# A change to a kernel

A Trainium2 kernel in raw Bass. Each change is traced through the code before it is run; then its result is given, and at the end why.

## The inputs

The reference program's inputs, by name, type and shape:

~~~text
x: float32 [6250, 128]
src: int32 [200000]
dst: int32 [200000]
edge_type_200: int32 [200000]
L0_gnn_emb_rel: float32 [200, 128]
L0_gnn_loop_weight: float32 [128, 128]
L0_gnn_attn_fc_w: float32 [128, 384]
L0_gnn_attn_fc2_w: float32 [1, 128]
L1_gnn_rel_embed: float32 [200, 128]
L1_gnn_W_r1: float32 [128, 128]
L1_gnn_W_sl1: float32 [128, 128]
L1_gnn_W_el1: float32 [128, 128]
L1_gnn_W_r2: float32 [128, 128]
L1_gnn_W_sl2: float32 [128, 128]
L1_gnn_W_el2: float32 [128, 128]
~~~

## The kernel

This version passes the check below. Parts that the changes do not touch are left out, as marked.

~~~python
from contextlib import ExitStack, contextmanager
import concourse.bass as bass
from concourse import mybir
F32 = mybir.dt.float32
BF16 = mybir.dt.bfloat16
I32 = mybir.dt.int32
ALU = mybir.AluOpType
ACT = mybir.ActivationFunctionType
AX = mybir.AxisListType.X
P = 128
N, D, R, E = 6250, 128, 200, 200000
TN = 125
NT = N // TN
PAIRS = NT // 2
C = 34
HC = C // 2
WIN = C * P
SAMP = 32
EP = 125
EW = E // EP
NS = EW // SAMP
NBMAX = -(-E // WIN)
PADW = -(-(NBMAX * WIN + WIN) // P)
PAD = P * PADW
NODST = 16383.0
HW = 132
GRP = 4
NG = -(-C // GRP)
L0_LINKS = 35
G = 5
KG = N // G
GB = 128
NGB = -(-KG // GB)
KGP = NGB * GB
GC = 2
GRAN = SAMP
GW = GC * P // GRAN
ROWP = 32
BG = 50
BD = BG * G
NB = KG // BG
HI = NT
CW = G * HI
RG = 5
NAB = 5
LEAD = 2
SLOPE = (1.0 / 8.0 + 1.0 / 3.0) / 2.0
EPS = 1e-5
assert NB * BG == KG and KG * G == N and BD == 2 * TN and (BG // 2) % NAB == 0 and 2 * CW <= 512 and CW <= 256
assert EP * EW == E and NS * SAMP == EW and NT * TN == N and PAIRS * 2 == NT
class Chain:
    def __init__(self, eng, sem, passed):
        self.passed = passed
        self.eng, self.sem, self.base, self.count = eng, sem, 0, 0
    def link(self, ins):
        ins.then_inc(self.sem, 1)
        self.count += 1
        self.eng.wait_ge(self.sem, self.base + self.count)
    def link_alone(self, ins):
        self.link(ins)
        self.eng.nop().then_inc(self.passed, 1)
    @contextmanager
    def turns(self, turn, each, turns):
        outer = self.base + self.count
        self.base, self.count = outer + turn * each, 0
        yield
        assert self.count == each, (self.count, each)
        self.base, self.count = outer + turns * each, 0
def build(nc, x, src, dst, etype, emb_rel, loop_w, fc_w, fc2_w, rel_emb, W_r, W_sl, W_el, out):
    ctx = ExitStack()
    with ctx:
        def sb(name, shape, dt=F32):
            return ctx.enter_context(nc.sbuf_tensor(name, shape, dt))
        def sem(name):
            return ctx.enter_context(nc.semaphore(name))
        def dram(name, shape, dt):
            return nc.dram_tensor(name, shape, dt, kind="Internal").ap()
        srcp, dstp, etp = (dram(n, (E + PAD,), I32) for n in ("src_padded", "dst_padded", "etype_padded"))
        rec = dram("edge_records", (E // GRAN + ROWP, 2 * GRAN), F32)
        starts = dram("group_starts", (KGP + NGB,), F32)
        table = [dram("rows0", (N, HW), F32), dram("rows1", (N, D), F32), dram("rows2", (N, D), F32)]
        arena = sb("arena", [P, 27680])
        arena_at = [0]
        def carve(shape, dt=F32):
            n = 1
            for d_ in shape[1:]:
                n *= d_
            n = n if dt in (F32, I32) else n // 2
            v_ = arena[:, arena_at[0]:arena_at[0] + n]
            arena_at[0] += n
            assert arena_at[0] <= 27680
            if dt != F32:
                v_ = v_.bitcast(dt)
            names = "abcd"[:len(shape) - 1]
            if len(names) > 1:
                v_ = v_.rearrange("p (%s) -> p %s" % (" ".join(names), " ".join(names)), **dict(zip(names[1:], shape[2:])))
            return v_
        res = sb("res", [P, NT, D])
        ys = sb("ys", [P, NT, D])
# ... lines 100 to 107 left out
        niso = sb("niso", [P, NT])
        rows = carve([P, 2, C, HW])
        srcw = sb("srcw", [P, 2, C], I32)
        dstw = sb("dstw", [P, 2, C], I32)
# ... lines 112 to 119 left out
        wexp = sb("wexp", [P, C + 1])
        hot = carve([P, C, P])
        hotb = carve([P, C, P], BF16)
        hotT = carve([P, C, P], BF16)
        toh = carve([P, C, R], BF16)
        xs = carve([P, NT, HW])
        arena_at[0] = 0
        AT = carve([P, 2, HI, BD], BF16)
        hs = carve([P, 3, NT, D], BF16)
        ohm = carve([P, RG, GC, CW], BF16)
        ohl = carve([P, RG, GC, P], BF16)
        idx = carve([P, 2 * GC, KGP], BF16)
        idxf = carve([P, 2, 2 * GC, BG])
        x1r = carve([P, 2, 2, D])
        arena_at[0] = 0
        recw = carve([P, NGB, GW, 2 * GRAN])
        recc = carve([P, 2, 2, GW * GRAN])
        rem = carve([P, 5, D])
        gmax = sb("gmax", [P, NG])
        bmax = sb("bmax", [P, 1])
        mrun = sb("mrun", [P, 2])
        mold = sb("mold", [P, 4])
        bm = sb("bm", [P, 2])
        bmr = sb("bmr", [P, 2, 2])
        bm3 = sb("bm3", [P, 3, 2], BF16)
        look = sb("look", [P, C, 2])
        acc = sb("acc", [P, 2, HW])
        cacc = sb("cacc", [P, 2, R])
        sT = sb("sT", [P, BD])
        gst_i = sb("gst_i", [P, 2, NGB], I32)
        gstf = sb("gstf", [P, 2, NGB])
        gidx = sb("gidx", [P, GW, NGB], I32)
        kcol = sb("kcol", [P, NGB])
# ... lines 153 to 194 left out
        bank = [ctx.enter_context(nc.psum_tensor(f"bank{i}", [P, 512], F32)) for i in range(8)]
        S = {}
        def s(name):
            if name not in S:
                S[name] = sem(name)
            return S[name]
        for name in ("recs_ready rec_stored padr_ready ld_src deg_ready pre_ps rp_ready rpT rpT_ready gst_stored st_pad "
                     "gst_loaded gi_ready wT_ready wT_ps idx_done ok_ps ok_ready tri_ready ld_w loads_x ld_dst ld_next "
                     "out_stored pads edges iotas consts nb_ready v3_ready vrb_ready vsd emb_t rrow_ps part_ready cnt_ps "
                     "lowT low_ps low_in dve_seq dve_passed pool_passed act_passed pool_c x_ready xt_ready mx_done mt_done "
                     "bm_ready lk_ready d_ready w_ready oh_ready mask_ready wm_ready acc_ready c_ready cc_ready ct_ready "
                     "ctc_ready er_ready er_done st_out sp_passed ").split():
            s(name)
        win = [sem(f"win{p}") for p in range(2)]
        win_free = [sem(f"win_free{p}") for p in range(2)]
        gath = [[sem(f"gath{p}{j}") for j in range(2)] for p in range(2)]
        wgat = [sem(f"wgat{b}") for b in range(NGB)]
        dense = [{n: sem(f"{n}_d{k}") for n in ("oh", "built", "ev", "dn", "st", "ou", "split", "x1_free", "seq")}
                 | {"x1": [sem(f"x1_d{k}{q}") for q in range(2)]} for k in range(2)]
        lay = [{"hot_ready": dense[k]["oh"], "acc_ready": dense[k]["dn"], "s_ready": dense[k]["st"], "sT_ready": dense[k]["built"],
                "sTc_ready": dense[k]["ev"], "o_ready": dense[k]["ou"],
                "win": [sem(f"win_{k}{p}") for p in range(2)],
                "win_free": [sem(f"win_free_{k}{p}") for p in range(2)],
                "gath": [[sem(f"gath_{k}{p}{j}") for j in range(2)] for p in range(2)]} for k in range(2)]
        ph = [{n: sem(f"{n}_ph{k}") for n in ("nsrc", "staged", "tp", "xt", "mp", "nd", "stored")
               + (("var", "rs") if k < 2 else ())} for k in range(3)]
        block = ctx.enter_context(nc.Block())
        def windows(eng, nb):
            @contextmanager
            def loop():
                with eng.Fori(0, PAIRS) as i:
                    with eng.Fori(0, nb) as b:
                        yield i, b, i * nb + b
            return loop()
        def at(t, q, i):
            return t[:, bass.ds(2 * i + q, 1), :].rearrange("p a f -> p (a f)")
        def window_list(a, start):
            return a[bass.ds(start, WIN)].rearrange("(p c) -> p c", c=C)
        @block.sync
        def _(sp):
            sp.dma_start(dall[0:EP, 0:EW], dst.rearrange("(p e) -> p e", p=EP)).then_inc(s("ld_dst"), 16)
# ... lines 236 to 255 left out
            nb = sp.value_load(plan_i[0:1, NT:NT + 1], min_val=1, max_val=NBMAX)
            def load_windows(win, free, x1=False):
                with windows(sp, nb) as (i, b, n):
                    for p in range(2):
                        first = sp.value_load(plan_i[0:1, bass.ds(2 * i + p, 1)], min_val=0, max_val=E)
                        sp.wait_ge(free[p], n + 1)
                        for a, w in ((srcp, srcw), (dstp, dstw), (etp, etw)):
                            sp.dma_start(w[:, p, :], window_list(a, first + b * WIN)).then_inc(win[p], 16)
                        if x1:
                            sp.dma_start(x1r[0:TN, p, 0, :], table[1][bass.ds((2 * i + p) * TN, TN)]).then_inc(win[p], 16)
            load_windows(win, win_free)
            sp.wait_ge(s("st_pad"), 1)
            sp.dma_start(starts[KG:KGP + NGB].rearrange("(a n) -> a n", a=1), part[0:1, 0:KGP + NGB - KG]).then_inc(s("gst_stored"), 16)
            sp.wait_ge(s("rpT_ready"), 1)
            sp.dma_start(starts[0:KG].rearrange("(t g) -> t g", g=TN // G), sT[0:NT, 0:TN // G]).then_inc(s("gst_stored"), 16)
            sp.wait_ge(s("gst_stored"), 32)
            for j in range(2):
                sp.dma_start(gstf[:, j, :], starts[j:j + KGP].rearrange("(b p) -> p b", p=GB),
                             allow_slow_non_contiguous=True).then_inc(s("gst_loaded"), 16)
            sp.wait_ge(s("ok_ready"), 1)
            ok = sp.value_load(ok_i[0:1, 0:1], min_val=0, max_val=1)
            for k in range(2):
                sp.wait_ge(ph[k + 1]["nsrc"], NT)
                sp.dma_start(table[k + 1].rearrange("(t p) f -> p t f", p=TN), ys[0:TN, :, :]).then_inc(ph[k + 1]["stored"], 16)
                if k == 1:
                    sp.wait_ge(ph[1]["stored"], 16)
                    with sp.If(ok):
                        def load_x1(B, q, n):
                            sp.wait_ge(dense[1]["x1_free"], n + 1)
                            sp.dma_start(x1r[0:TN, q, :, :], table[1][bass.ds(B * BD, BD)].rearrange("(h p) f -> p h f", p=TN))\
                                .then_inc(dense[1]["x1"][q], 16)
                        with sp.Fori(0, NB // 2) as i:
                            for q in range(2):
                                load_x1(2 * i + q, q, 2 * i + q)
                        load_x1(NB - 1, 0, NB - 1)
                    with sp.Else():
                        load_windows(lay[k]["win"], lay[k]["win_free"], True)
                else:
                    with sp.If(ok):
                        sp.nop().then_inc(s("sp_passed"), 1)
                    with sp.Else():
                        load_windows(lay[k]["win"], lay[k]["win_free"])
            sp.wait_ge(s("st_out"), 1)
            sp.dma_start(out.rearrange("(t p) f -> p t f", p=TN), ys[0:TN, :, :]).then_inc(s("out_stored"), 16)
            sp.wait_ge(s("out_stored"), 16)
        @block.gpsimd
        def _(pool):
            pool.memset(padz[:, 0:PADW], 0).then_inc(s("pads"), 1)
            pool.memset(padz[:, PADW:2 * PADW], int(NODST)).then_inc(s("pads"), 1)
            pool.iota(iota_i[:], [[1, 256]], base=0, channel_multiplier=0).then_inc(s("iotas"), 1)
            pool.iota(thr_i[:], [[TN, NT + 1]], base=0, channel_multiplier=0).then_inc(s("iotas"), 1)
            pool.iota(kcol_i[:], [[CW * GB, NGB]], base=0, channel_multiplier=CW).then_inc(s("iotas"), 1)
            pool.iota(jw_i[:], [[WIN, NBMAX]], base=0, channel_multiplier=0).then_inc(s("iotas"), 1)
            pool.memset(ident[:], 0.0).then_inc(s("pool_c"), 1)
            pool.wait_ge(s("pool_c"), 1)
# ... lines 311 to 317 left out
            for p in range(2):
                pool.nop().then_inc(win_free[p], 1)
                for k in range(2):
                    pool.nop().then_inc(lay[k]["win_free"][p], 1)
            for k in range(3):
                pool.nop().then_inc(ph[k]["tp"], 2)
            def stage_rows(k, source):
                with pool.Fori(0, PAIRS) as i:
                    for q in range(2):
                        if k > 0:
                            pool.wait_ge(ph[k]["nsrc"], 2 * i + q + 1)
                        pool.wait_ge(ph[k]["tp"], 2 * i + q + 1)
                        pool.tensor_copy(stage[:, q, :], source[:, bass.ds(2 * i + q, 1), 0:D].rearrange("p a f -> p (a f)"))\
                            .then_inc(ph[k]["staged"], 1)
            pool.wait_ge(s("loads_x"), 16)
# ... lines 333 to 335 left out
            def gather(tab, width, stored, win, gath, n0, lists=48):
                pool.wait_ge(stored, 16)
                with windows(pool, nb) as (i, b, n):
                    for p in range(2):
                        pool.wait_ge(win[p], (n + 1) * lists)
                        pool.nop().then_inc(s("pool_passed"), 1)
                        for c in range(C):
                            pool.indirect_dma_start(
                                out=rows[:, p, c, 0:width], out_offset=None, in_=tab,
                                in_offset=bass.IndirectOffsetOnAxis(ap=srcw[:, p, c:c + 1], axis=0)
                            ).then_inc(gath[p][c // HC], 16)
# ... lines 347 to 349 left out
            for b in range(NGB):
                for j in range(GW):
                    pool.indirect_dma_start(
                        out=recw[:, b, j, :], out_offset=None, in_=rec,
                        in_offset=bass.IndirectOffsetOnAxis(ap=gidx[:, j, b:b + 1], axis=0)).then_inc(wgat[b], 16)
            pool.wait_ge(s("ok_ready"), 1)
            ok = pool.value_load(ok_i[0:1, 0:1], min_val=0, max_val=1)
            for k in range(2):
                with pool.If(ok):
                    pool.nop().then_inc(s("pool_passed"), 1)
                with pool.Else():
                    gather(table[k + 1], D, ph[k + 1]["stored"], lay[k]["win"], lay[k]["gath"], k + 1, 48 + 16 * k)
        @block.scalar
        def _(act):
# ... lines 364 to 373 left out
            def node_phase(k):
                with act.Fori(0, PAIRS) as i:
                    if k > 0:
                        for q in range(2):
                            act.wait_ge(ph[k]["nsrc"], 2 * i + q + 1)
                            act.wait_ge(ph[k]["tp"], 2 * i + q + 1)
                            act.activation(stage[:, q, :], at(ys, q, i), ACT.Copy).then_inc(ph[k]["staged"], 1)
                    for q in range(2):
                        act.wait_ge(ph[k]["tp"], 2 * i + q + 3)
                        act.activation(nT[:, q, :], bank[q][:, 0:P], ACT.Copy).then_inc(ph[k]["xt"], 1)
            node_phase(0)
            with windows(act, nb) as (i, b, n):
                for p in range(2):
                    t = 2 * n + p
# ... lines 388 to 398 left out
                    act.wait_ge(s("er_ready"), t + 1)
                    act.activation(erT[:, bass.ds((2 * i + p) * TN, TN)], bank[6][:, 0:TN], ACT.Copy).then_inc(s("er_done"), 1)
            act.wait_ge(ph[1]["var"], 2)
            act.activation(rstd[:], mv[:, :, 1], ACT.Sqrt, bias=epst[:, 0:1]).then_inc(ph[1]["rs"], 1)
            act.activation(norm[:], degs[:], ACT.Sqrt).then_inc(ph[1]["rs"], 1)
            node_phase(1)
            for b in range(NGB):
                act.wait_ge(s("wT_ps"), b + 1)
                act.activation(idx[:, :, b * GB:(b + 1) * GB], bank[4 + b % 2][:, :].rearrange("p (m g) -> p m g", g=GB), ACT.Copy)\
                    .then_inc(s("idx_done"), 1)
            act.wait_ge(s("ok_ready"), 1)
            ok = act.value_load(ok_i[0:1, 0:1], min_val=0, max_val=1)
            for k in range(2):
                if k == 1:
                    node_phase(2)
                with act.If(ok):
                    X = dense[k]
                    def block(B, q):
                        act.wait_ge(X["dn"], B + 1)
                        for m in range(BG // 2):
                            act.wait_ge(X["built"], B * BG + 2 * m + 2 + RG)
                            act.activation(AT[:, q, :, 2 * m * G:2 * m * G + 2 * G],
                                           bank[m % NAB][:, 0:2 * CW].rearrange("p (d h) -> p h d", h=HI), ACT.Copy).then_inc(X["ev"], 1)
                    with act.Fori(0, NB // 2) as i:
                        for q in range(2):
                            block(2 * i + q, q)
                    block(NB - 1, 0)
                with act.Else():
                    act.nop().then_inc(s("act_passed"), 1)
            act.wait_ge(ph[0]["var"], 1)
            act.activation(rstd[:], mv[:, :, 1], ACT.Sqrt, bias=epst[:, 0:1]).then_inc(ph[0]["rs"], 1)
        @block.tensor
        def _(pe):
            pe.wait_ge(s("consts"), 2)
            pe.wait_ge(s("part_ready"), 1)
            pe.matmul(bank[7][0:1, 0:NT + 2], ones[0:EP, 0:1], part[0:EP, :], start=True, stop=True).then_inc(s("cnt_ps"), 1)
            pe.wait_ge(s("ld_w"), 16 * 14)
            for j in range(3):
                m = pe.matmul(bank[4][:, j:j + 1], wfc[:, j * D:(j + 1) * D], w2[:, 0:1], start=True, stop=True)
            m.then_inc(s("v3_ready"), 1)
            pe.transpose(bank[5][:, 0:P], embr[:, 0, :], ident[:])
            pe.transpose(bank[5][:, P:R], embr[0:R - P, 1, :], ident[0:R - P, 0:R - P]).then_inc(s("emb_t"), 1)
            pe.wait_ge(s("vrb_ready"), 1)
            pe.matmul(bank[6][:, 0:R], vrb[:], embT[:], start=True, stop=True).then_inc(s("rrow_ps"), 1)
            def node_phase(k, rhs, width):
                with pe.Fori(0, PAIRS) as i:
                    for q in range(2):
                        pe.wait_ge(ph[k]["staged"], 2 * i + q + 1)
                        pe.transpose(bank[q][:, 0:P], stage[:, q, :], ident[:]).then_inc(ph[k]["tp"], 1)
                    for q in range(2):
                        pe.wait_ge(ph[k]["xt"], 2 * i + q + 1)
                        pe.wait_ge(ph[k]["nd"], 2 * i + q + 1)
                        pe.matmul(bank[2 + q][:, 0:width], nT[:, q, :], rhs, start=True, stop=True).then_inc(ph[k]["mp"], 1)
            pe.wait_ge(s("vsd"), 1)
            pe.wait_ge(s("loads_x"), 16)
# ... lines 454 to 456 left out
            pe.wait_ge(s("low_in"), 1)
            pe.matmul(bank[4][:, 256:257], ones[0:1, :], lows[0:1, 2:3], start=True, stop=True).then_inc(s("low_ps"), 1)
            pe.wait_ge(s("nb_ready"), 1)
            nb = pe.value_load(plan_i[0:1, NT:NT + 1], min_val=1, max_val=NBMAX)
            with windows(pe, nb) as (i, b, n):
                for p in range(2):
                    t = 2 * n + p
# ... lines 464 to 489 left out
                    pe.wait_ge(s("ctc_ready"), 2 * t + 2)
                    pe.matmul(bank[6][:, 0:P], relr[:, 0, :], cT[:, 0, :], start=True, stop=False)
                    pe.matmul(bank[6][:, 0:P], relr[0:R - P, 1, :], cT[0:R - P, 1, :], start=False, stop=True).then_inc(s("er_ready"), 1)
            pe.wait_ge(s("deg_ready"), 1)
            pe.matmul(bank[7][:, 0:NT], tri[0:TN, :], degt[0:TN, :], start=True, stop=True)
            pe.matmul(bank[7][:, 64:64 + NT], ones[0:TN, :], degt[0:TN, :], start=True, stop=True).then_inc(s("pre_ps"), 1)
            pe.wait_ge(s("rp_ready"), 1)
            pe.wait_ge(s("er_done"), nb * NT)
            pe.transpose(bank[6][:, 0:P], tmp[:, 0, :], ident[:]).then_inc(s("rpT"), 1)
            pe.wait_ge(s("ok_ps"), 1)
            pe.matmul(bank[6][0:1, 256:257], ones[:, 0:1], fin[:, 0:1], start=True, stop=True).then_inc(s("ok_ps"), 1)
            node_phase(1, wself[:, 0, :], 2 * D)
            for b in range(NGB):
# ... lines 503 to 511 left out
            for k in range(2):
                if k == 1:
                    node_phase(2, wself[:, 1, :], 2 * D)
                with pe.If(ok):
                    X = dense[k]
                    pe.wait_ge(ph[k + 1]["mp"], NT)
                    pe.wait_ge(ph[k + 1]["nd"], NT + 2)
                    def build(B, g):
                        m, half = g // 2, g % 2
                        pe.wait_ge(X["oh"], B * BG + g + 1)
                        if half == 0:
                            pe.wait_ge(X["ev"], B * (BG // 2) + m + 1)
                        for c in range(GC):
                            r = pe.matmul(bank[m % NAB][:, half * CW:(half + 1) * CW], ohl[:, g % RG, c, :], ohm[:, g % RG, c, :],
                                          start=(c == 0), stop=(c == GC - 1))
                        r.then_inc(X["built"], 1)
                    def product(B, q, h):
                        if h == 0:
                            pe.wait_ge(X["ev"], (B + 1) * (BG // 2) + NAB)
                        for j in range(3):
                            r = pe.matmul(bank[5 + q][:, 0:BD], hs[0:TN, j, h, :], AT[0:TN, q, h, :],
                                          start=(h == 0 and j == 0), stop=(h == HI - 1 and j == 2))
                        if h == HI - 1:
                            r.then_inc(X["dn"], 1)
                    def project(B):
                        pe.wait_ge(X["st"], B + 1)
                        for hh in range(2):
                            r = pe.matmul(bank[7][0:TN, hh * D:(hh + 1) * D], sT[:, hh * TN:(hh + 1) * TN], wr[:, k, :],
                                          start=True, stop=True)
                        r.then_inc(X["ou"], 1)
                    def block(B, q, before):
                        for g in range(BG + LEAD):
                            if g < BG:
                                build(B, g)
                            if g == 12 and before >= 2:
                                project(B - 2)
                            if g >= LEAD and before >= 1:
                                product(B - 1, 1 - q, g - LEAD)
                    block(0, 0, 0)
                    pe.wait_ge(X["split"], 1)
                    block(1, 1, 1)
                    with pe.Fori(1, NB // 2) as i:
                        for q in range(2):
                            block(2 * i + q, q, 2)
                    block(NB - 1, 0, 2)
                    for h in range(HI):
                        product(NB - 1, 0, h)
                    project(NB - 2)
                    project(NB - 1)
                with pe.Else():
                    L = lay[k]
                    with windows(pe, nb) as (i, b, n):
                        for p in range(2):
                            t = 2 * n + p
                            for c in range(C):
                                if c % HC == 0:
                                    pe.wait_ge(L["gath"][p][c // HC], (n + 1) * (16 * HC))
                                pe.wait_ge(L["hot_ready"], t * C + c + 1)
                                m = pe.matmul(bank[3 + p][:, 0:D], hot[:, c, :], rows[:, p, c, 0:D], start=(c == 0), stop=(c == C - 1))
                            m.then_inc(L["acc_ready"], 1)
                            pe.wait_ge(L["s_ready"], t + 1)
                            pe.transpose(bank[5][:, 0:P], agg[:], ident[:]).then_inc(L["sT_ready"], 1)
                            pe.wait_ge(L["sTc_ready"], t + 1)
                            pe.matmul(bank[6][0:TN, 0:D], sT[:, 0:TN], wr[:, k, :], start=True, stop=True).then_inc(L["o_ready"], 1)
        @block.vector
        def _(v):
            ch = Chain(v, s("dve_seq"), s("dve_passed"))
# ... lines 579 to 652 left out
            for k in range(3):
                v.nop().then_inc(ph[k]["nd"], 2)
            v.nop().then_inc(s("mx_done"), 2)
            v.nop().then_inc(s("mt_done"), 2)
            with v.Fori(0, PAIRS) as i:
                for q in range(2):
# ... lines 659 to 673 left out
            LINKS = 2 * L0_LINKS
            with windows(v, nb) as (i, b, n), ch.turns(n, LINKS, nb * PAIRS):
                for p in range(2):
# ... lines 677 to 689 left out
                    def reduce_group(g):
                        w = min(GRP, C - g * GRP)
                        v.wait_ge(s("xt_ready"), t * NG + g + 1)
                        return v.tensor_reduce(gmax[:, g:g + 1], bank[g % 2][:, 0:w * P], AX, ALU.max).then_inc(s("mx_done"), 1)
                    for g in range(NG):
                        for c in range(g * GRP, min(C, g * GRP + GRP)):
# ... lines 696 to 704 left out
                    def max_of(o, top):
                        link(v.scalar_tensor_tensor(mold[:, 2:3], top, low[:, 1:2], bt, ALU.add, ALU.add))
                        link(v.scalar_tensor_tensor(o, mold[:, 2:3], 0.01, mold[:, 2:3], ALU.mult, ALU.max))
# ... lines 708 to 710 left out
                    max_of(bm[:, 1:2], mrun[:, p:p + 1])
                    v.nop().then_inc(s("dve_passed"), 1)
                    link(v.tensor_copy(bm[:, 0:1], bt))
                    link(v.tensor_copy(bm3[:, 0, :], bm[:]))
# ... lines 715 to 740 left out
                    v.wait_ge(s("acc_ready"), t + 1)
                    v.nop().then_inc(win_free[p], 1)
                    link(v.tensor_tensor(fin[:, 0:1], wexp[:, C:C + 1], first, ALU.mult))
                    link(v.scalar_tensor_tensor(acc[:, p, 0:D + 2], acc[:, p, 0:D + 2], fin[:, 0:1], bank[3][:, 0:D + 2], ALU.mult, ALU.add))
# ... lines 745 to 762 left out
                    link_alone(v.tensor_copy(at(mv, p, i), fin[:, 6:8]))
            v.nop().then_inc(ph[1]["var"], 2)
            v.nop().then_inc(s("deg_ready"), 1)
            v.memset(part[0:1, :], float(E)).then_inc(s("st_pad"), 1)
            v.wait_ge(s("pre_ps"), 1)
# ... lines 768 to 787 left out
            def layer_norm(k):
                v.wait_ge(ph[k]["rs"], 2 if k == 1 else 1)
                if k == 1:
                    v.reciprocal(norm[:], norm[:])
                link_alone(v.reciprocal(rstd[:], rstd[:]))
                with v.Fori(0, PAIRS) as i:
                    for q in range(2):
                        tl = bass.ds(2 * i + q, 1)
                        v.tensor_scalar(at(ys, q, i), at(ys, q, i), mv[:, tl, 0:1].rearrange("p a f -> p (a f)"), rstd[:, tl],
                                        ALU.subtract, ALU.mult).then_inc(ph[k]["nsrc"], 1)
            def self_messages(k):
                with v.Fori(0, PAIRS) as i, ch.turns(i, 2, PAIRS):
                    for q in range(2):
                        tl = bass.ds(2 * i + q, 1)
                        v.wait_ge(ph[k + 1]["mp"], 2 * i + q + 1)
                        link(v.tensor_scalar(tmp[:, q, :], bank[2 + q][:, D:2 * D], niso[:, tl], None, ALU.mult))
                        v.scalar_tensor_tensor(at(res, q, i), bank[2 + q][:, 0:D], iso[:, tl], tmp[:, q, :],
                                               ALU.mult, ALU.add).then_inc(ph[k + 1]["nd"], 1)
                v.wait_ge(ph[k + 1]["nd"], NT + 2)
            layer_norm(1)
            self_messages(0)
            for b in range(NGB):
                v.wait_ge(wgat[b], 16 * GW)
                if b >= 2:
                    v.wait_ge(s("wT_ps"), b - 1)
                for m in range(2):
                    w = recw[:, b, :, m * GRAN:(m + 1) * GRAN]
                    o = recc[:, b % 2, m, :].rearrange("p (j r) -> p j r", r=GRAN)
                    r = v.tensor_scalar(o, w, kcol[:, b:b + 1], None, ALU.subtract) if m == 0 else v.tensor_copy(o, w)
                r.then_inc(s("wT_ready"), 1)
            v.wait_ge(s("idx_done"), NGB)
            ok = v.value_load(ok_i[0:1, 0:1], min_val=0, max_val=1)
            def dense_layer(k):
                X = dense[k]
                dc = Chain(v, X["seq"], s("dve_passed"))
                v.nop().then_inc(X["built"], RG)
                v.nop().then_inc(X["ev"], NAB)
                v.nop().then_inc(X["dn"], 2)
                v.nop().then_inc(X["x1_free"], 2)
                for j in range(0, NT, 5):
                    part_ = slice(j, j + 5)
                    dc.link(v.tensor_copy(hs[:, 0, part_, :], ys[:, part_, :]))
                    dc.link(v.tensor_tensor(rem[:], ys[:, part_, :], hs[:, 0, part_, :], ALU.subtract))
                    dc.link(v.tensor_copy(hs[:, 1, part_, :], rem[:]))
                    dc.link(v.tensor_tensor(hs[:, 2, part_, :], rem[:], hs[:, 1, part_, :], ALU.subtract))
                v.nop().then_inc(X["split"], 1)
                def one_hots(B, q, g):
                    v.wait_ge(X["built"], B * BG + g + 1)
                    for c in range(GC):
                        v.tensor_scalar(ohm[:, g % RG, c, :], iotab[:, 0:CW], idxf[:, q, c, g:g + 1], None, ALU.is_equal)
                        r = v.tensor_scalar(ohl[:, g % RG, c, :], iotab[:, 0:P], idxf[:, q, GC + c, g:g + 1], None, ALU.is_equal)
                    r.then_inc(X["oh"], 1)
                def sums(B, q):
                    v.wait_ge(X["dn"], B + 3)
                    v.tensor_tensor(sT[:], bank[5 + q][:, 0:BD], erT[:, bass.ds(B * BD, BD)], ALU.add).then_inc(X["st"], 1)
                def finish(B, q):
                    tl = bass.ds(B * 2, 2)
                    t2 = tmp[0:TN, :, :]
                    v.wait_ge(X["ou"], B + 1)
                    dc.link(v.tensor_tensor(t2, bank[7][0:TN, 0:2 * D].rearrange("p (h f) -> p h f", h=2),
                                            norm[0:TN, tl][:, :, None].broadcast_to([TN, 2, D]), ALU.mult))
                    dc.link(v.tensor_tensor(t2, t2, res[0:TN, tl, :], ALU.add))
                    if k == 0:
                        dc.link(v.scalar_tensor_tensor(ys[0:TN, tl, :], t2, SLOPE, t2, ALU.mult, ALU.max))
                        return
                    t3 = x1r[0:TN, q, :, :]
                    dc.link(v.scalar_tensor_tensor(t2, t2, SLOPE, t2, ALU.mult, ALU.max))
                    v.wait_ge(X["x1"][q], B_count(B, q))
                    dc.link(v.tensor_tensor(t2, t2, t3, ALU.add))
                    v.nop().then_inc(X["x1_free"], 1)
                    v.tensor_scalar(ys[0:TN, tl, :], t2, 1.0, None, ALU.mult)
                    for hh in range(2):
                        dc.link_alone(v.bn_stats(stat[0:TN, :], tmp[0:TN, hh, :]))
                        dc.link_alone(v.bn_aggr(fin[0:TN, 6:8], stat[0:TN, :]))
                        dc.link_alone(v.tensor_copy(mv[0:TN, bass.ds(B * 2 + hh, 1), :].rearrange("p a f -> p (a f)"), fin[0:TN, 6:8]))
                def B_count(B, q):
                    return (turn_of(B) + 1) * 16
                def turn_of(B):
                    return B // 2 if isinstance(B, int) else halves[0]
                halves = [None]
                def block(B, q, before, half_before=None):
                    dc.link_alone(v.tensor_copy(idxf[:, q, :, :], idx[:, :, bass.ds(B * BG, BG)]))
                    for g in range(BG):
                        one_hots(B, q, g)
                        if before >= 2 and g == 4:
                            sums(B - 2, q)
                        if before >= 2 and g == 20:
                            halves[0] = half_before
                            finish(B - 2, q)
                block(0, 0, 0)
                block(1, 1, 1)
                each = 2 * (1 + (3 if k == 0 else 10))
                with v.Fori(1, NB // 2) as i, dc.turns(i - 1, each, NB // 2 - 1):
                    for q in range(2):
                        block(2 * i + q, q, 2, i - 1)
                block(NB - 1, 0, 2)
                for B, q in ((NB - 2, 1), (NB - 1, 0)):
                    sums(B, q)
                    finish(B, q)
            def gathered_layer(k):
                L = lay[k]
                gc = Chain(v, dense[k]["seq"], s("dve_passed"))
                with windows(v, nb) as (i, b, n), gc.turns(n, 2 * (4 + 4 * k), nb * PAIRS):
                    for p in range(2):
                        t = 2 * n + p
                        tl = bass.ds(2 * i + p, 1)
                        v.wait_ge(L["win"][p], (n + 1) * (48 + 16 * k))
                        gc.link(v.tensor_scalar(dl[:], dstw[:, p, :], thr[:, tl], None, ALU.subtract))
                        for c in range(C):
                            v.tensor_scalar(hot[:, c, :], iota[:, 0:P], dl[:, c:c + 1], None, ALU.is_equal).then_inc(L["hot_ready"], 1)
                        v.wait_ge(L["acc_ready"], t + 1)
                        gc.link(v.scalar_tensor_tensor(acc[:, p, 0:D], acc[:, p, 0:D], later[:, bass.ds(b, 1)], bank[3 + p][:, 0:D],
                                                       ALU.mult, ALU.add))
                        v.tensor_copy(agg[:], acc[:, p, 0:D]).then_inc(L["s_ready"], 1)
                        v.wait_ge(L["sT_ready"], t + 1)
                        v.tensor_tensor(sT[:, 0:TN], bank[5][:, 0:TN], erT[:, bass.ds((2 * i + p) * TN, TN)], ALU.add)\
                            .then_inc(L["sTc_ready"], 1)
                        v.wait_ge(L["o_ready"], t + 1)
# ... lines 906 to 909 left out
                        if k == 0:
                            gc.link(v.scalar_tensor_tensor(yt, t0, SLOPE, t0, ALU.mult, ALU.max))
                        else:
                            gc.link(v.scalar_tensor_tensor(t1, t0, SLOPE, t0, ALU.mult, ALU.max))
                            gc.link(v.tensor_tensor(t0, x1r[0:TN, p, 0, :], t1, ALU.add))
# ... lines 915 to 917 left out
                            gc.link_alone(v.tensor_copy(mv[0:TN, tl, :].rearrange("p a f -> p (a f)"), fin[0:TN, 6:8]))
                        v.nop().then_inc(L["win_free"][p], 1)
            for k in range(2):
                if k == 1:
                    v.nop().then_inc(ph[2]["nsrc"], NT)
                    self_messages(1)
                v.wait_ge(ph[k + 1]["stored"], 16)
                with v.If(ok):
                    dense_layer(k)
                with v.Else():
                    gathered_layer(k)
            v.nop().then_inc(ph[0]["var"], 1)
            layer_norm(0)
            v.wait_ge(ph[0]["nsrc"], NT)
            v.nop().then_inc(s("st_out"), 1)
_INS = ['x', 'src', 'dst', 'edge_type_200', 'L0_gnn_emb_rel', 'L0_gnn_loop_weight', 'L0_gnn_attn_fc_w', 'L0_gnn_attn_fc2_w',
        'L1_gnn_rel_embed', 'L1_gnn_W_r1', 'L1_gnn_W_sl1', 'L1_gnn_W_el1', 'L1_gnn_W_r2', 'L1_gnn_W_sl2', 'L1_gnn_W_el2']
def kernel(**inputs):
# ... lines 936 to 941 left out
    for name in _INS:
        v = _np.ascontiguousarray(inputs[name])
        arrays[f"in_{name}_dram"] = v
        a[name] = nc.dram_tensor(f"in_{name}_dram", v.shape, _mybir.dt.from_np(v.dtype), kind="ExternalInput").ap()
    out = nc.dram_tensor("out_0_dram", (N, D), F32, kind="ExternalOutput").ap()
# ... lines 947 to 953 left out
~~~

## The check

Each version is built for the chip and then run in the instruction-level simulator with its race detector on. The run must end, and the outputs must be finite and agree with the reference within bounds. A version can fail by a data race, a semaphore race, a deadlock, NaN or inf, wrong values, a read of memory that it has not written, or a refusal by the build. The simulator fills memory that was never written with NaN and refuses most reads of bytes that still belong to an earlier tile.

## Change 1, to the kernel above

~~~diff
--- before.py
+++ after.py
@@ -78,6 +78,7 @@
         srcp, dstp, etp = (dram(n, (E + PAD,), I32) for n in ("src_padded", "dst_padded", "etype_padded"))
         rec = dram("edge_records", (E // GRAN + ROWP, 2 * GRAN), F32)
         starts = dram("group_starts", (KGP + NGB,), F32)
+        counts = dram("counts", (NB, TN, HI * BD), BF16)
         table = [dram("rows0", (N, HW), F32), dram("rows1", (N, D), F32), dram("rows2", (N, D), F32)]
         arena = sb("arena", [P, 27680])
         arena_at = [0]
@@ -208,6 +209,8 @@
         win = [sem(f"win{p}") for p in range(2)]
         win_free = [sem(f"win_free{p}") for p in range(2)]
         gath = [[sem(f"gath{p}{j}") for j in range(2)] for p in range(2)]
+        at_stored = [sem(f"at_stored{q}") for q in range(2)]
+        at_loaded = [sem(f"at_loaded{q}") for q in range(2)]
         wgat = [sem(f"wgat{b}") for b in range(NGB)]
         dense = [{n: sem(f"{n}_d{k}") for n in ("oh", "built", "ev", "dn", "st", "ou", "split", "x1_free", "seq")}
                  | {"x1": [sem(f"x1_d{k}{q}") for q in range(2)]} for k in range(2)]
@@ -280,19 +283,32 @@
                 if k == 1:
                     sp.wait_ge(ph[1]["stored"], 16)
                     with sp.If(ok):
-                        def load_x1(B, q, n):
+                        sp.wait_ge(dense[0]["dn"], NB + 2)
+                        for q in range(2):
+                            sp.wait_ge(at_stored[q], 16 * ((NB + 1 - q) // 2 + 1))
+                        def load_block(B, q, n):
+                            sp.wait_ge(dense[1]["dn"], n + 1)
+                            sp.dma_start(AT[0:TN, q, :, :].rearrange("p h d -> p (h d)"),
+                                         counts[bass.ds(B, 1)].rearrange("a p c -> (a p) c")).then_inc(at_loaded[q], 16)
                             sp.wait_ge(dense[1]["x1_free"], n + 1)
                             sp.dma_start(x1r[0:TN, q, :, :], table[1][bass.ds(B * BD, BD)].rearrange("(h p) f -> p h f", p=TN))\
                                 .then_inc(dense[1]["x1"][q], 16)
                         with sp.Fori(0, NB // 2) as i:
                             for q in range(2):
-                                load_x1(2 * i + q, q, 2 * i + q)
-                        load_x1(NB - 1, 0, NB - 1)
+                                load_block(2 * i + q, q, 2 * i + q)
+                        load_block(NB - 1, 0, NB - 1)
                     with sp.Else():
                         load_windows(lay[k]["win"], lay[k]["win_free"], True)
                 else:
                     with sp.If(ok):
-                        sp.nop().then_inc(s("sp_passed"), 1)
+                        def store_counts(B, q):
+                            sp.wait_ge(dense[0]["ev"], (B + 1) * (BG // 2) + NAB)
+                            sp.dma_start(counts[bass.ds(B, 1)].rearrange("a p c -> (a p) c"),
+                                         AT[0:TN, q, :, :].rearrange("p h d -> p (h d)")).then_inc(at_stored[q], 16)
+                        with sp.Fori(0, NB // 2) as i:
+                            for q in range(2):
+                                store_counts(2 * i + q, q)
+                        store_counts(NB - 1, 0)
                     with sp.Else():
                         load_windows(lay[k]["win"], lay[k]["win_free"])
             sp.wait_ge(s("st_out"), 1)
@@ -413,16 +429,22 @@
                     node_phase(2)
                 with act.If(ok):
                     X = dense[k]
-                    def block(B, q):
+                    def block(B, q, half):
                         act.wait_ge(X["dn"], B + 1)
+                        act.wait_ge(at_stored[q], 16 * (half + 1))
                         for m in range(BG // 2):
                             act.wait_ge(X["built"], B * BG + 2 * m + 2 + RG)
                             act.activation(AT[:, q, :, 2 * m * G:2 * m * G + 2 * G],
                                            bank[m % NAB][:, 0:2 * CW].rearrange("p (d h) -> p h d", h=HI), ACT.Copy).then_inc(X["ev"], 1)
-                    with act.Fori(0, NB // 2) as i:
+                    if k == 0:
                         for q in range(2):
-                            block(2 * i + q, q)
-                    block(NB - 1, 0)
+                            act.nop().then_inc(at_stored[q], 16)
+                        with act.Fori(0, NB // 2) as i:
+                            for q in range(2):
+                                block(2 * i + q, q, i)
+                        block(NB - 1, 0, NB // 2)
+                    else:
+                        act.nop().then_inc(s("act_passed"), 1)
                 with act.Else():
                     act.nop().then_inc(s("act_passed"), 1)
             act.wait_ge(ph[0]["var"], 1)
@@ -526,7 +548,7 @@
                                           start=(c == 0), stop=(c == GC - 1))
                         r.then_inc(X["built"], 1)
                     def product(B, q, h):
-                        if h == 0:
+                        if h == 0 and k == 0:
                             pe.wait_ge(X["ev"], (B + 1) * (BG // 2) + NAB)
                         for j in range(3):
                             r = pe.matmul(bank[5 + q][:, 0:BD], hs[0:TN, j, h, :], AT[0:TN, q, h, :],
@@ -547,17 +569,33 @@
                                 project(B - 2)
                             if g >= LEAD and before >= 1:
                                 product(B - 1, 1 - q, g - LEAD)
-                    block(0, 0, 0)
-                    pe.wait_ge(X["split"], 1)
-                    block(1, 1, 1)
-                    with pe.Fori(1, NB // 2) as i:
-                        for q in range(2):
-                            block(2 * i + q, q, 2)
-                    block(NB - 1, 0, 2)
-                    for h in range(HI):
-                        product(NB - 1, 0, h)
-                    project(NB - 2)
-                    project(NB - 1)
+                    if k == 0:
+                        block(0, 0, 0)
+                        pe.wait_ge(X["split"], 1)
+                        block(1, 1, 1)
+                        with pe.Fori(1, NB // 2) as i:
+                            for q in range(2):
+                                block(2 * i + q, q, 2)
+                        block(NB - 1, 0, 2)
+                        for h in range(HI):
+                            product(NB - 1, 0, h)
+                        project(NB - 2)
+                        project(NB - 1)
+                    else:
+                        def loaded_block(B, q, half, before=True):
+                            pe.wait_ge(at_loaded[q], 16 * (half + 1))
+                            for h in range(HI):
+                                product(B, q, h)
+                                if h == 12 and before:
+                                    project(B - 1)
+                        pe.wait_ge(X["split"], 1)
+                        loaded_block(0, 0, 0, False)
+                        loaded_block(1, 1, 0)
+                        with pe.Fori(1, NB // 2) as i:
+                            for q in range(2):
+                                loaded_block(2 * i + q, q, i)
+                        loaded_block(NB - 1, 0, NB // 2)
+                        project(NB - 1)
                 with pe.Else():
                     L = lay[k]
                     with windows(pe, nb) as (i, b, n):
@@ -820,8 +858,9 @@
             def dense_layer(k):
                 X = dense[k]
                 dc = Chain(v, X["seq"], s("dve_passed"))
-                v.nop().then_inc(X["built"], RG)
-                v.nop().then_inc(X["ev"], NAB)
+                if k == 0:
+                    v.nop().then_inc(X["built"], RG)
+                    v.nop().then_inc(X["ev"], NAB)
                 v.nop().then_inc(X["dn"], 2)
                 v.nop().then_inc(X["x1_free"], 2)
                 for j in range(0, NT, 5):
@@ -874,9 +913,19 @@
                         if before >= 2 and g == 20:
                             halves[0] = half_before
                             finish(B - 2, q)
+                if k == 1:
+                    def loaded_block(B, q, half):
+                        halves[0] = half
+                        sums(B, q)
+                        finish(B, q)
+                    with v.Fori(0, NB // 2) as i, dc.turns(i, 2 * 10, NB // 2):
+                        for q in range(2):
+                            loaded_block(2 * i + q, q, i)
+                    loaded_block(NB - 1, 0, NB // 2)
+                    return
                 block(0, 0, 0)
                 block(1, 1, 1)
-                each = 2 * (1 + (3 if k == 0 else 10))
+                each = 2 * (1 + 3)
                 with v.Fori(1, NB // 2) as i, dc.turns(i - 1, each, NB // 2 - 1):
                     for q in range(2):
                         block(2 * i + q, q, 2, i - 1)
~~~

### Trace

1. The hunks, in order.
   - A DRAM tensor `counts` of (NB, TN, HI*BD) bf16 is added.
   - Semaphores `at_stored[q]` and `at_loaded[q]` are added.
   - SP, k=1: waits on `dense[0]["dn"]` and `at_stored`, then `load_block` fills `AT` and `x1r`. SP, k=0: `store_counts` copies `AT` to `counts`.
   - ACT: evacuation happens only at k=0, with an added `at_stored` wait and two priming nops of 16.
   - PE: the `ev` wait is kept only for k=0. Layer 1 gets its own `loaded_block` on banks 5, 6 and 7.
   - DVE: `built` and `ev` are primed only at k=0. Layer 1 loops over `sums` and `finish` with 20 links per turn, and layer 0's `each` is fixed at 8.

2. Shapes. KG=1250, NB=25, BD=250, HI=50, so a row of `counts` holds 12500 bf16, or 25000 bytes. `AT[0:TN, q]` is [125, 50, 250], flattened to [125, 12500]. `counts[bass.ds(B,1)]` flattens to [125, 12500]. Both sides are bf16, so no cast is asked of SP, and HWDGE is legal. Slowest dim 125 gives k=5 engines with 25 rows each, far below 65,535 descriptors. The step leaves partitions by dim 0 only. SBUF does not grow.

3. Does each store read finished bytes? `store_counts` waits `ev` >= (B+1)*25+5. With the DVE priming of 5, B=0 needs 30, which is 25 evacuations of block 0. B=13 needs 355 and B=24 needs 630. ACT writes columns 10m..10m+9 for m=0..24 and all h, on 128 partitions, so all 250 columns of 125 rows are defined. Closed by the `ev` wait.

4. Does ACT overwrite `AT[q]` while a store reads it? ACT waits `at_stored[q]` >= 16*(half+1). Block 0 needs 16, given by its own nop. Block 2 needs 32, the nop plus store 0. Block 24, half 12, needs 208, the nop plus stores 0..22 (12 of them). The PE reader is still covered by `dn` >= B+1.
   Can two stores in flight share one count? Store B+2 needs `ev` of block B+2, and ACT starts that block only after store B is fully counted. At most one store per q is in flight, so partial counts of 16 cannot mix.

5. `at_stored` takes both an engine increment and DMA increments. The Trainium skill's DMA page ("DMA: Bandwidth & Descriptors") advises a dedicated semaphore that is 0 at its first DMA use; here it holds 16. Is a wait then ambiguous? The nop precedes every evacuation on ACT, evacuation precedes `ev`, and `ev` precedes the store. The increments are therefore ordered, and each threshold is met by exactly one set. The ordering is sound, but the departure from that advice stays as a residual risk.

6. The start of layer 1 loads. SP waits `dense[0]["dn"]` >= 27: 2 primed plus 25 products, so no layer-0 matmul still reads `AT`. It waits `at_stored[0]` >= 16*(26//2+1)=224: nop plus 13 stores (B=0,2..24). `at_stored[1]` >= 16*(25//2+1)=208: nop plus 12 stores. Both totals are reachable and final. That orders DRAM write before DRAM read, and through `ev` orders ACT's last `AT` writes before the loads.

7. Load reuse. `load_block` n waits `dense[1]["dn"]` >= n+1. n=0 and n=1 pass on the primed 2; n=2 needs 3, product(0) done; n=24 needs 25, product(22) done. Each is the previous reader of the same q. PE waits `at_loaded[q]` >= 16*(half+1): B=0 gives 16, B=13 (q=1, half 6) gives 112, B=24 gives 208, which is 13 loads. Load n+2 follows product(n), which itself waited for load n, so no two loads of one q are in flight. Removing the `ev` wait is replaced by this one.

8. Is there a cycle between SP, PE and DVE? Load 2 of `AT` needs product(0). Its `x1` part needs `x1_free` >= 3, finish(0), which needs project(0). That sits at h=12 of PE block 1, whose `AT` load 1 is already issued. `x1` part 3 needs finish(1), hence project(1) in PE block 2, whose `AT` part was issued before any `x1` wait of n=3. At the end, project(23) is in block 24 and project(24) follows it. No cycle.

9. Banks 5 and 6. product(B) overwrites what sums(B-2) reads. project(B-2), inside block B-1, waited `st` >= B-1, so that read is complete. For B=0 and 1 the earlier readers are layer 0's sums, covered by its final project waits. sums(B) reads one bank while product(B+1) fills the other.

10. Bank 7 is the suspicious one, since the one-hot wait that formerly held project back is gone. project(B-1) writes bank 7; does finish(B-2) still read it? project waits `st` >= B, set by sums(B-1), which DVE issues after finish(B-2), whose bank-7 read is a `dc.link` with its own wait. For B=1 the earlier reader belongs to layer 0 and is ordered through `split`. The chain holds without `oh`.

11. `sT`: sums(B) overwrites it while project(B-1) may read it? DVE already waited `ou` >= B in finish(B-1). `hs` in layer 1: DVE rewrites it after `ou` >= 25 of layer 0, all products being earlier in PE order; PE waits `split` before its first layer-1 product.

12. Chain counts. finish at k=1 has 4 links and 2*3 `link_alone`, 10 per block, 20 per turn; sums has none. The loop runs i=0..11 with `turns(i, 20, 12)`, after 40 links from the split. Layer 0: idxf 1 plus finish 3, twice, is 8. `B_count` in the loop uses halves[0]=i, giving (i+1)*16; B=24 gives 208. `x1` receives 13 increments for q=0. All agree.

13. Removed priming of `dense[1]["built"]` and `["ev"]`: in the true branch no layer-1 instruction waits on them, since ACT takes a nop and PE skips build. The else branch uses the same semaphores through `lay[1]`, unprimed before and after.

14. Values: the adjacency counts come from `idx`, which does not depend on the layer; layer 1 formerly rebuilt the same `AT`. bf16 to bf16 copies keep the bits, and the product order over h and j is unchanged.

15. Weighing. The riskiest new access is the SP load over `AT[0:TN, q]`, closed by `dn` >= n+1 and by the initial waits 27, 224 and 208. Bank 7 closes by `st`. What remains is the mixed engine and DMA use of `at_stored`, ordered in the code though against the usual advice. The forecast is that the version passes.

Verdict before the run: it passes the check (chance of passing: 83 in 100).

### Result

The version failed with a data race.

~~~text
RaceCondition: Single-core race (core 0)
WRITE(arena) without proper synchronization with prior op WRITE(arena) that updates at_loaded0 to 16, but this WRITE only waited on at_loaded0 >= 0. The prior op is SDMA packets on HWDGE queue of SP (qSPDynamicHW) engines 0,1,2,3,4 (#194 on engine 0).
Prior Instruction I-298 :  SP DMACopy out=[dt.bfloat16@arena_set:[[55360, 125], [1, 12500]], R64[SP_bcreg0_lo:SP_bcreg0_hi]] in=[dt.bfloat16@counts_set:R[SP_tmp_296][[12500, 125], [1, 12500]], R64[SP_bcreg0_lo:SP_bcreg0_hi]] queue=qSPDynamicHW mode=Copy oob_is_err=True cce_op=AluOpType.bypass single_packet=False ant_dge_precooked=True  update:S[at_loaded0]+=16
Current Instruction I-9442 : DVE TensorTensor wait:S[seq_d1]>=1 out=[dt.float32@arena_set+6144:[[27680, 128], [1, 640]]] in=[dt.float32@ys_set:[[6400, 128], [1, 640]], dt.bfloat16@arena_set+25000:[[55360, 128], [1, 640]]] op=AluOpType.subtract  update:S[seq_d1]++1
~~~

## Trying a fix

The DVE write at float32 offset 6144 is `rem`: `recw` takes 5120 words and `recc` 1024. `rem` ends at 6784, while `AT[q]` covers 6250 words each, so it crosses both halves. The prior write is the SP load into `AT` at offset 0. `load_block` passes on `dense[1]["dn"]`, primed by 2 before the split. Formerly ACT refilled `AT` through `built` and `oh`, behind the split; the new load's `dn` wait lost that order. SP must wait for `dense[1]["split"]`, whose nop follows the linked `rem` accesses. The opposite slip exists too: the last `store_counts` reads may still run when layer 1 writes `rem`, because `at_stored` is awaited only after the `table[2]` store. Those waits belong before it: DVE waits for that store.

~~~diff
--- before.py
+++ after.py
@@ -285,6 +285,5 @@
                     with sp.If(ok):
                         sp.wait_ge(dense[0]["dn"], NB + 2)
-                        for q in range(2):
-                            sp.wait_ge(at_stored[q], 16 * ((NB + 1 - q) // 2 + 1))
+                        sp.wait_ge(dense[1]["split"], 1)
                         def load_block(B, q, n):
                             sp.wait_ge(dense[1]["dn"], n + 1)
@@ -310,4 +309,6 @@
                                 store_counts(2 * i + q, q)
                         store_counts(NB - 1, 0)
+                        for q in range(2):
+                            sp.wait_ge(at_stored[q], 16 * ((NB + 1 - q) // 2 + 1))
                     with sp.Else():
                         load_windows(lay[k]["win"], lay[k]["win_free"])
~~~

Every layer-1 load now follows all `rem` accesses, and every count store finishes before the `table[2]` store that releases the layer-1 split. The thresholds stay 224 and 208, and the stores need only layer-0 evacuations, so no cycle arises. `split` gets one increment and is also awaited by PE. The main risk is a further ordering fault hidden behind the first race; the printed bank, count and buffer chains appear to close. Chance of passing: 86 in 100.

The patched version passed the check.

The pass, in the simulator and not on a chip, bears out the `split` wait: it cures the reported fault but also holds the first `x1r` loads. The moved waits, untested alone, add more order than needed. "may still run" is false: count and `table[2]` stores use the same five rings, where the later `stored` increments follow the earlier reads. The move gives up their overlap. Moving `rem` to words clear of `AT` and of every other buffer live at that time would be another cure.

## Why change 1 failed

The deciding rule is that two writes of the same bytes need an order, whatever names the tensors carry. It comes from the message, and the Trainium skill ("Trainium Architecture — The Big Picture") also calls unsynced concurrent access to the same memory a real hazard. Before the change, the one-hots that DVE issued after its split kept ACT's refill behind the scratch. A chip could corrupt `hs` or the reloaded counts (not run).

The trace in hindsight. Step 7 recorded that "n=0 and n=1 pass on the primed 2" and then closed the load on "the previous reader of the same q". It assumed that only instructions naming `AT` touch those bytes. The two `arena_at[0] = 0` resets and the printed `carve` shapes show that `rem` is a third user. Step 11 examined the split loop but followed only `hs`, and treated PE's `split` wait as enough although SP waited on no such signal.

Step 13 saw that layer 1 no longer builds one-hots but did not ask what `oh` and `built` had ordered. Step 15's closure of the riskiest access is therefore false. Step 14's statements about `idx`, the bf16 copies and the product order are true, but they do not show unchanged values while `rem` and the loads into `AT` are unordered. The residual risk kept from step 5 was not this failure; the patched version keeps that mixed use of `at_stored`. The wait counts in steps 3, 4, 6, 7 and 12 recount correctly.

To carry over. When a buffer carved from a reused arena gets a new writer, compute its word range and check every other carve on it, scratch included. Also check whether a semaphore primed early lets the new writer start before that scratch is finished.
